# A change to a kernel

A Trainium2 kernel in raw Bass. Each change is traced through the code before it is run; then its result is given, and at the end why.

## The inputs

From the reference program:

~~~python
kernel_name = 'mk_seq_preln_d1_jaxref_r2_9c740d'
~~~

The reference program's inputs, by name, type and shape:

~~~text
L0_attn_x: float32 [8, 1024, 512]
L0_attn_W_DQ: float32 [512, 128]
L0_attn_W_UQ: float32 [128, 512]
L0_attn_W_QR: float32 [128, 256]
L0_attn_W_DKV: float32 [512, 128]
L0_attn_W_UK: float32 [128, 512]
L0_attn_W_UV: float32 [128, 512]
L0_attn_W_KR: float32 [512, 16]
L0_attn_W_O: float32 [512, 512]
L0_ffn_w_gate: float32 [1408, 512]
L0_ffn_w_up: float32 [1408, 512]
L0_ffn_w_down: float32 [512, 1408]
~~~

## The kernel

This version passes the check below. Parts that the changes do not touch are left out, as marked.

~~~python
from contextlib import ExitStack
import numpy as np
import concourse.bass as bass
from concourse import mybir
F32 = mybir.dt.float32
F32R = mybir.dt.float32r
I32 = mybir.dt.int32
U8 = mybir.dt.uint8
ALU = mybir.AluOpType
ACT = mybir.ActivationFunctionType
AX_X = mybir.AxisListType.X
P = 128
BANK = 512
S = 1024
D = 512
HEADS, DH, DR = 16, 32, 16
LAT = 128
DC = D // P
NI = 4
# ... lines 20 to 25 left out
SCALE = 1.0 / float(np.sqrt(np.float32(DH + DR)))
P_MAX = float(np.exp(CLIP * SCALE))
P_MIN = float(np.exp(-CLIP * SCALE))
def rope_tables():
    inv = np.power(np.float32(10000.0), -np.arange(0, DR, 2, dtype=np.float32) / np.float32(DR)).astype(np.float32)
    ang = np.arange(S, dtype=np.float32)[:, None] * inv
    cos, sin = np.cos(ang).T, np.sin(ang).T
    reps = P // (DR // 2)
    turn = np.tile(np.concatenate([-sin, sin]), (P // DR, 1))
    planes = [np.tile(-sin, (reps, 1)), np.tile(cos, (reps, 1)), np.tile(sin, (reps, 1)), turn]
    return np.ascontiguousarray(np.stack(planes).astype(np.float32))
def own(eng, sem, count):
    eng.wait_ge(sem, count)
# ... lines 39 to 43 left out
SCALES_STEPS, ROUND_STEPS = 4, 3
# ... lines 45 to 48 left out
def fp4_scales(dve, x, amax, scale, inv, sem, base):
    dve.tensor_reduce(amax, blocks_of(x), AX_X, ALU.max, apply_absolute_value=True).then_inc(sem, 1)
    own(dve, sem, base + 1)
    dve.tensor_scalar(scale, amax, SIXTH * MAGIC, MIN_SCALE * MAGIC, ALU.mult, ALU.max).then_inc(sem, 1)
    own(dve, sem, base + 2)
    dve.reciprocal(inv, scale).then_inc(sem, 1)
    own(dve, sem, base + 3)
    dve.tensor_scalar(inv, inv, TIES, None, ALU.mult).then_inc(sem, 1)
CODE_ZERO = 64.0
CODE_STEP = float(2 ** 23)
CODES = 4
CONSTANT_BYTES = float(np.frombuffer(bytes([64] * CODES), np.float32)[0])
def fp4_half_scales(dve, x, amax, scale, inv, sem, base):
    dve.tensor_reduce(amax, blocks_of(x), AX_X, ALU.max, apply_absolute_value=True).then_inc(sem, 1)
    own(dve, sem, base + 1)
    dve.tensor_scalar(scale, amax, SIXTH / 2, MIN_SCALE / 2, ALU.mult, ALU.max).then_inc(sem, 1)
    own(dve, sem, base + 2)
    dve.reciprocal(inv, scale).then_inc(sem, 1)
    own(dve, sem, base + 3)
    dve.tensor_scalar(inv, inv, TIES / CODE_STEP, None, ALU.mult).then_inc(sem, 1)
def fp4_round(dve, y, big, tmp, sem, base):
    bits = big.bitcast(I32)
    dve.tensor_scalar(bits, bits, EXPONENT, TOP_MANTISSA, ALU.bitwise_and, ALU.bitwise_or).then_inc(sem, 1)
    own(dve, sem, base + 1)
    dve.scalar_tensor_tensor(out=tmp, in0=big, scalar=1.5, in1=y, op0=ALU.max, op1=ALU.add).then_inc(sem, 1)
    own(dve, sem, base + 2)
    dve.scalar_tensor_tensor(out=y, in0=big, scalar=1.5, in1=tmp, op0=ALU.max, op1=ALU.subtract,
# ... lines 76 to 83 left out
class Front:
    def __init__(self, nc, ctx, t):
        def sb(name, shape, dt=F32):
            return ctx.enter_context(nc.sbuf_tensor("sb_" + name, shape, dt, side="right"))
        def sem(name):
            return ctx.enter_context(nc.semaphore(name))
        self.kq_raw = sb("kq_raw", [P, 2, S])
        self.qr = sb("qr0", [P, S], F32R)
        self.kr_hi, self.kr_lo = (sb(f"kr_{x}0", [P, S], F32R) for x in ("hi", "lo"))
        self.v = sb("v0", [P, S // P, P])
# ... lines 94 to 98 left out
        self.piece_amax, self.piece_scale, self.piece_inv = (sb(f"piece_{x}", [P, WP // QB])
                                                             for x in ("amax", "scale", "inv"))
        self.bound = sb("bound", [P, P])
        self.ones = sb("ones", [P, DH])
        self.s_cst = sem("cst")
        self.raw_loaded = sem("raw_loaded")
        self.loaded = [sem(f"group_loaded{s}") for s in range(2)]
# ... lines 106 to 112 stand in the diff
        for s in range(2):
            for c in range(2):
                sp.dma_start(self.rq_v[s, c, b, :, :, cols], self.r_out[:, half, s, c]).then_inc(self.stored[half], 16)
# ... lines 116 to 120 left out
        sp.dma_start(self.t["wq_all"][n], self.piece_y[:]).then_inc(self.piece_stored, 16)
    def load_raw(self, sp, g):
        for k in range(2):
# ... lines 124 to 133 stand in the diff
    def load_values(self, sp, g, done, v):
        sp.dma_start(v[:], self.t["v"][g].rearrange("(k p) d -> p k d", p=P)).then_inc(done, 16)
def projections(nc, t, B, front):
    with ExitStack() as ctx:
        def sb(name, shape, dt=F32):
            return ctx.enter_context(nc.sbuf_tensor("sb_" + name, shape, dt))
        def sem(name):
            return ctx.enter_context(nc.semaphore(name))
# ... lines 142 to 148 left out
        kr_raw = sb("kr_raw", [P, DC, DR])
# ... lines 150 to 154 left out
        moments = sb("moments", [P, 4, 2])
        vareps = sb("vareps", [P, 4])
        negmean = sb("negmean", [P, 4])
        rstd = sb("rstd", [P, 4])
        shift = sb("shift", [P, 4])
# ... lines 160 to 164 left out
        rope = sb("rope", [P, 4, S])
        turned_kr = sb("turned_kr", [DR, 2, BANK])
# ... lines 167 to 183 left out
        s_rstd = sem("rstd_done")
# ... lines 185 to 202 left out
        kq_v = t["kq"].rearrange("k (b m i) p t -> k b (i p) m t", m=GROUPS, i=NI)
# ... lines 204 to 231 left out
        def _(sp):
# ... lines 233 to 266 left out
            def body(n, b, half, last):
# ... lines 268 to 273 left out
                for s in range(2):
                    for copy in range(2):
                        sp.dma_start(t["kr"][s, b * 2 + copy, :, cols],
                                     kr_out[0:DR, half, s, :]).then_inc(stored[half], 16)
# ... lines 278 to 296 left out
        def _(pool):
            pool.memset(mhalf[:], -0.5).then_inc(s_rstd, 1)
            pool.sem_inc(rope_lo, 2)
            pool.wait_ge(s_rstd, 1)
            def inverse_deviation(m):
# ... lines 302 to 304 left out
                pool.tensor_tensor(rstd[:], vareps[:], mhalf[:], ALU.pow).then_inc(s_rstd, 1)
                own(pool, s_rstd, m * 2 + 2)
                pool.tensor_tensor(shift[:], negmean[:], rstd[:], ALU.mult).then_inc(s_rstd, 1)
# ... lines 308 to 314 left out
            def body(n, b, half, last):
                for k, name in enumerate(("KR", "R")):
# ... lines 317 to 325 left out
                    pool.tensor_tensor(lo, a, hi, ALU.subtract).then_inc(rope_lo, 1)
# ... lines 327 to 330 left out
        def _(act):
            def normalise(m, u):
                act.wait_ge(s_rstd, m * 2 + 3)
                for s in range(2):
                    j = 2 * u + s
                    i = act.activation(xhat[:, u, s, :], xin[:, u, s, :], ACT.Identity, bias=shift[:, j:j + 1],
                                       scale=rstd[:, j:j + 1])
                i.then_inc(xin_free, 1)
# ... lines 339 to 342 left out
            def round_x(u, number, ring_slot):
                act.wait_ge(ps_ready, number + 1)
                src = ring[ring_slot][:].rearrange("p s (c q) -> p s c q", c=DC)
                dst = xt_hi[:, :, u * 256:(u + 1) * 256].rearrange("p c (s q) -> p s c q", s=2)
                for s in range(2):
                    i = act.copy(dst[:, s], src[:, s])
                i.then_inc(act_hi, 1)
# ... lines 350 to 356 left out
            def body(n, b, half, last):
                units = units_of(last)
                act.wait_ge(stored[half], b * STORES1 + STORES1)
                for name in units:
# ... lines 361 to 379 left out
                    if name == ("R" if last else "K1"):
                        act.wait_ge(rope_sum, n * 2 + 1)
                        act.copy(kr_out[0:DR, half, 0, :].bitcast(F32R), turned_kr[:, 0, :]).then_inc(rope_hi, 1)
# ... lines 383 to 387 left out
        def _(dve):
# ... lines 389 to 392 left out
            def row_stats(m):
# ... lines 394 to 399 left out
                for j in range(4):
                    dve.bn_aggr(moments[:, j, :], stats[:, j, :]).then_inc(s_stat, 1)
                own(dve, s_stat, m * 10 + 8)
                if not (isinstance(m, int) and m == 0):
                    dve.wait_ge(s_rstd, m * 2 + 1)
                dve.tensor_scalar(negmean[:], moments[:, :, 0], -1.0, None, ALU.mult).then_inc(s_stat, 1)
                dve.tensor_scalar(vareps[:], moments[:, :, 1], LN_EPS, None, ALU.add).then_inc(s_stat, 1)
            def rest_of_x(u, where, hi_count, free_count):
                dve.wait_ge(act_hi, hi_count)
                src = ring[where][:].rearrange("p s (c q) -> p s c q", c=DC)
                dst = xt_lo[:, :, u * 256:(u + 1) * 256].rearrange("p c (s q) -> p s c q", s=2)
                hi = xt_hi[:, :, u * 256:(u + 1) * 256].rearrange("p c (s q) -> p s c q", s=2)
                for s in range(2):
                    i = dve.tensor_tensor(dst[:, s], src[:, s], hi[:, s].bitcast(F32), ALU.subtract)
                i.then_inc(dve_free, 1)
                if u == 1:
                    own(dve, dve_free, free_count)
                    dve.sem_inc(xt_done, 1)
            row_stats(0)
            dve.wait_ge(s_whi, 1)
            dve.tensor_tensor(w_lo[:, 0:O_KR], w_raw[:, 0:O_KR], w_hi[:, 0:O_KR].bitcast(F32),
                              ALU.subtract).then_inc(s_wlo, 1)
# ... lines 422 to 425 left out
            for parity in range(2):
                dve.tensor_copy(krw[:, :, 8 * parity:8 * parity + 8], kr_raw[:, :, parity:DR:2]).then_inc(s_kr, 1)
                dve.tensor_copy(krw[:, :, 40 - 8 * parity:48 - 8 * parity], kr_raw[:, :, parity:DR:2]).then_inc(s_kr, 1)
# ... lines 429 to 433 left out
            dve.tensor_tensor(w_lo[:, O_KR:NW], w_raw[:, O_KR:NW], w_hi[:, O_KR:NW].bitcast(F32),
                              ALU.subtract).then_inc(s_wlo, 1)
# ... lines 436 to 438 left out
            def quantise_first(n):
# ... lines 440 to 444 left out
                dve.tensor_tensor(y, blocks_of(piece_in[:]), spread(piece_inv[:], WP // QB),
                                  ALU.mult).then_inc(piece_ready, 1)
            def quantise_rest(n):
                own(dve, piece_ready, n + 1)
                dve.tensor_scalar(piece_big[:], piece_y[:], MAGIC, None, ALU.mult).then_inc(piece_magic, 1)
# ... lines 450 to 452 left out
                dve.tensor_tensor(y, y, spread(piece_scale[:], WP // QB), ALU.mult).then_inc(piece_done, 1)
            def body(n, b, half, last):
                units = units_of(last)
                his = [u for u in HI1 if u in units]
                for name in units:
# ... lines 458 to 461 left out
                    if name[0] == "C":
                        k = int(name[1])
                        dve.wait_ge(act_hi, hi_count)
                        dve.tensor_tensor(c_lo[:, k], ps[:, 0], c_hi[:, k].bitcast(F32),
                                          ALU.subtract).then_inc(dve_free, 1)
                    elif name == "KR":
# ... lines 468 to 471 left out
                        dve.tensor_tensor(turned_kr[:, 1, :], ps[32:32 + DR, 0, :], rope[32:32 + DR, 3, pos],
                                          ALU.mult).then_inc(dve_free, 1)
                    elif name == "R":
# ... lines 475 to 479 left out
                        dve.tensor_tensor(turned[:, 1], ps[:, 1, :].unsqueeze(1).to_broadcast([P, 2, BANK]),
                                          rope[:, 0:2, pos], ALU.mult).then_inc(dve_free, 1)
                        if not last:
                            quantise_rest(n)
                    elif name[0] == "X":
                        rest_of_x(int(name[1]), slot(units, name), hi_count,
# ... lines 486 to 553 left out
            blocks(pe, body)
RING2 = 3
PROBS = 6
# ... lines 557 to 563 stand in the diff
TOTAL = "total"
DENOMS = [0, 1, 2, 3, 8, 9, 10, 11, TOTAL]
DENOMS_AT = {3: [0], 4: [1], 5: [2], 6: [3], 9: [8], 11: [9]}
# ... lines 567 to 576 left out
CHUNK = 2 * NI * S // P
class Ahead:
    def __init__(self, nc, ctx, t):
        def sb(name, shape, dt=F32):
            return ctx.enter_context(nc.sbuf_tensor("sb_" + name, shape, dt))
        def sem(name):
            return ctx.enter_context(nc.semaphore(name))
        self.ident = sb("ident3", [P, P])
        self.x1 = sb("x1", [P, 4, D])
# ... lines 586 to 611 left out
        self.inv_v = t["dinv"].rearrange("a p c -> (a p c)").rearrange("(b g i j q) -> b j i g q", g=GROUPS, i=NI, q=P,
# ... lines 613 to 621 left out
    def load_x(self, sp, b, j):
        i = j % 2
        b, j = (b + 1, j - TILES) if j >= TILES else (b, j)
        sp.dma_start(self.x1[:, j % 4, :], self.x_v[b, j]).then_inc(self.x_loaded[i], 16)
    def load_inverse(self, sp, b, j):
        b, j = (b + 1, j - TILES) if j >= TILES else (b, j)
        for i in range(NI):
            sp.dma_start(self.inv_in[i * DH:(i + 1) * DH],
                         self.inv_v[b, j, i].unsqueeze(0).to_broadcast([DH, GROUPS, P])).then_inc(self.inv_loaded, 16)
    def divide_tile(self, pool, i, inverses, loads):
# ... lines 632 to 634 left out
        pool.tensor_tensor(at, at, self.inv_in[:], ALU.mult).then_inc(self.at_divided, 1)
# ... lines 636 to 644 left out
def attention(nc, t, B, front, ahead):
    with ExitStack() as ctx:
        def sb(name, shape, dt=F32):
            return ctx.enter_context(nc.sbuf_tensor("sb_" + name, shape, dt))
        def sem(name):
            return ctx.enter_context(nc.semaphore(name))
# ... lines 651 to 653 left out
        split0 = [sb(f"{x}0", [P, S], F32R) for x in ("k_hi", "k_lo", "q_hi", "q_lo")]
        split1 = [sb(f"{x}1", [P, S], F32R) for x in ("k_hi", "k_lo", "q_hi", "q_lo")]
        low_probs = sb("probs", [P, PROBS - 2, NI, BANK])
# ... lines 657 to 659 left out
        qr = [front.qr, sb("qr1", [P, S], F32R)]
        kr_hi = [front.kr_hi, sb("kr_hi1", [P, S], F32R)]
        kr_lo = [front.kr_lo, sb("kr_lo1", [P, S], F32R)]
        v_sb = [front.v, sb("v1", [P, S // P, P])]
# ... lines 664 to 679 left out
        loaded = front.loaded
# ... lines 681 to 692 left out
        dn_v = t["dn"].rearrange("a p c -> (a p c)").rearrange("(g i q) -> g i q", i=NI, q=S)
# ... lines 694 to 706 left out
        def following(it2, s):
# ... lines 708 to 722 left out
        def _(sp):
            def load_raw(it2, s):
                g = it2 * 2 + s
                sp.wait_ge(raw_split, g * 2 + 2)
# ... lines 727 to 736 stand in the diff
                sp.wait_ge(w_done, it2 + 1)
                sp.dma_start(t["wq_all"][2 * B + it2], w_sb[:]).then_inc(w_stored, 16)
            def store(it2, s, half):
# ... lines 740 to 743 left out
                sp.dma_start(dn_v[it2 * 2 + s, :, half * BANK:(half + 1) * BANK],
                             d_sb[0:P:DH, :]).then_inc(d_stored[half], 16)
# ... lines 746 to 753 left out
            def body(it2, s, first, last):
                if not first:
                    store(*preceding(it2, s), 1)
                    if not last:
                        sp.wait_ge(pv_done, step_no(it2, s, 0) + PROBS)
                        load(*following(it2, s))
# ... lines 760 to 766 left out
                if last:
                    sp.dma_start(ahead.ident[:], t["ident"]).then_inc(ahead.s_id, 16)
                    sp.dma_start(ahead.x1[:], t["W_O"].rearrange("(c p) n -> p c n", p=P)).then_inc(ahead.s_wo, 16)
# ... lines 770 to 796 left out
        def _(pool):
            ahead.divide_tile(pool, 0, 16 * NI, 16)
        @block.scalar
        def _(act):
# ... lines 801 to 811 left out
            def exponentials(it2, s, k, first, between=None):
# ... lines 813 to 826 left out
                for pair in range(2):
                    act.wait_ge(sc_ready, number * 2 + (pair + 1))
                    act.activation(probs(k)[:, 2 * pair:2 * pair + 2, off:BANK],
                                   scores[(2 * k + pair) % RING2][:, :, off:BANK], ACT.Exp,
                                   scale=SCALE).then_inc(sc_free, 1)
# ... lines 832 to 844 left out
            def body(it2, s, first, last):
                for k in range(NS):
# ... lines 847 to 864 left out
                    if last and 7 <= k < 7 + GROUPS:
                        if k == 7:
                            act.wait_ge(ahead.s_wo, 16)
                        act.copy(ahead.wo_hi[:, k - 7], ahead.x1[:, k - 7]).then_inc(ahead.s_wo_hi, 1)
# ... lines 869 to 873 left out
        def _(dve):
# ... lines 875 to 903 left out
            def rest_of_raw(it2, s, k):
                dve.wait_ge(raw_rounded, it2 * 4 + (s * 2 + k + 1))
                dve.tensor_tensor((k_lo, q_lo)[k][s][:], kq_raw[:, k], (k_hi, q_hi)[k][s][:].bitcast(F32),
                                  ALU.subtract).then_inc(raw_split, 1)
# ... lines 908 to 911 left out
            def rest_of_wo(c):
                dve.wait_ge(ahead.s_wo_hi, c + 1)
                dve.tensor_tensor(ahead.wo_lo[:, c], ahead.x1[:, c], ahead.wo_hi[:, c].bitcast(F32),
                                  ALU.subtract).then_inc(ahead.s_wo_lo, 1)
            def body(it2, s, first, last):
# ... lines 917 to 920 left out
                for k in range(NS):
# ... lines 922 to 948 left out
                    elif k == 10 and s == 1:
                        add_sums(it2, s, 1)
                        own(dve, w_rounded, rounded + 2)
                        dve.scalar_tensor_tensor(out=w_sb[:], in0=w_big[:], scalar=1.5, in1=w_tmp[:], op0=ALU.max,
                                                 op1=ALU.subtract, reverse1=True).then_inc(w_rounded, 1)
                    elif k == 3:
# ... lines 955 to 957 left out
                        dve.tensor_scalar(w_inv[:], w_inv[:], TIES, None, ALU.mult).then_inc(w_scaled, 1)
# ... lines 959 to 976 left out
                    elif k == 11 and s == 0:
# ... lines 978 to 981 left out
                        dve.tensor_tensor(w, blocks_of(w_in[:]), spread(w_inv[:], WP // QB), ALU.mult).then_inc(w_y, 1)
                    elif k == 11:
                        own(dve, w_rounded, rounded + 3)
                        dve.tensor_tensor(w, w, spread(w_scale[:], WP // QB), ALU.mult).then_inc(w_done, 1)
# ... lines 986 to 989 left out
        def _(pe):
            pe.sem_inc(pv_done, PROBS)
            pe.wait_ge(s_cst, 3)
            for n in range(WARM_UP):
                pe.matmul(ps_d[0:DH, 0:DH], ones[:], bound[:, 0:DH], start=True, stop=True)
            def score(it2, s, k):
                number = step_no(it2, s, k)
                half, j, off = STEPS[k]
                if k == 0:
                    pe.wait_ge(loaded[s], it2 * LOADS2 + LOADS2)
# ... lines 1000 to 1002 left out
                rounds = [(k_hi, q_hi), (k_lo, q_hi), (k_hi, q_lo), (kr_hi, qr), (kr_lo, qr)]
                pe.wait_ge(sc_free, number * 2 + 2)
                for n, (key, query) in enumerate(rounds):
                    for i in range(NI):
                        rows = slice(DH * i, DH * i + DH)
# ... lines 1008 to 1011 left out
            def weigh(it2, s, k):
# ... lines 1013 to 1018 left out
                for i in range(NI):
                    rows = slice(DH * i, DH * i + DH)
# ... lines 1021 to 1023 left out
            def denominators(it2, s, k):
# ... lines 1025 to 1035 left out
                for i in range(NI):
                    mm = pe.matmul(ps_d[DH * i:DH * i + DH, off:BANK], ones[:], src[:, i, off:BANK], start=start,
# ... lines 1038 to 1040 left out
            def body(it2, s, first, last):
                for k in range(NS):
                    if k + 1 < NS:
                        score(it2, s, k + 1)
                    elif not last:
                        score(*following(it2, s), 0)
                    if k > 0:
                        weigh(it2, s, k - 1)
                    elif not first:
# ... lines 1050 to 1064 left out
TILES = S // P
UNROLL3 = 4
PREP_SLOTS = 7
# ... lines 1068 to 1074 stand in the diff
            return ctx.enter_context(nc.sbuf_tensor("sb_" + name, shape, dt))
        def sem(name):
            return ctx.enter_context(nc.semaphore(name))
        ring = [ctx.enter_context(nc.psum_tensor(f"p3_ring{i}", [P, 2, BANK], F32)) for i in range(RING3 - 1)]
        ring.append(ahead.ps_od)
        ident, x1, at_in, stage = ahead.ident, ahead.x1, ahead.at_in, ahead.stage
# ... lines 1081 to 1084 left out
        tiles = B * S // P
        bodies = tiles // UNROLL3
        xq = sb("xq", [P, D])
        x_big = sb("x_big", [P, D])
        xt_hi, xt_lo = (sb(f"xq_{x}", [P, DC, P], F32R) for x in ("hi", "lo"))
        last_o, last_d = xq, x_big
# ... lines 1091 to 1104 left out
        code_zero = sb("code_zero", [P, 1])
        ht_hi, ht_lo = (sb(f"ht_{x}", [P, FC, P], F32R) for x in ("hi", "lo"))
        stats = sb("stats3", [P, 6])
# ... lines 1108 to 1113 stand in the diff
        all_denoms = B * GROUPS * len(DENOMS)
        h_inv = sb("h_inv", [P, F // QB])
        h_scale = sb("h_scale", [P, 3 * (P // CODES)])
# ... lines 1117 to 1119 left out
        last_stored = sem("last_stored")
        ps_ready = sem("p3_ps_ready")
        ps_free = sem("p3_ps_free")
        ln_steps = sem("ln_steps")
        stats_seen = sem("stats_seen")
# ... lines 1125 to 1130 stand in the diff
        h_scaled = sem("h_scaled")
        h_y = sem("h_y")
        h_magic = sem("h_magic")
        h_round = sem("h_round")
# ... lines 1135 to 1137 left out
        constants = sem("ffn_constants")
# ... lines 1139 to 1150 left out
        def exists(q, r):
            return not isinstance(q, int) or 0 <= q * UNROLL3 + r < tiles
# ... lines 1153 to 1165 left out
        def count(q, r, each, plus=0):
            return q * (UNROLL3 * each) + (r * each + plus)
# ... lines 1168 to 1182 left out
        last_dn = t["dn"].rearrange("a p c -> (a p c)").rearrange("(g i q) -> g i q", i=NI, q=S)[B * GROUPS - 1, :, BANK:S]
# ... lines 1184 to 1206 left out
        def _(sp):
            def store(b, j):
# ... lines 1209 to 1212 left out
                sp.dma_start(out_v[b, j], x1[:, r % 4, :]).then_inc(stored[r % 4], 16)
            def by_blocks(sc):
                return sc.rearrange("c (a r) -> a c r", r=P // CODES)
            def store_x_scale(q, r):
                sp.wait_ge(x_turned_done, count(q, r, 1, 1))
                sp.dma_start(by_blocks(x_sc), x_turned[:]).then_inc(x_scale_stored, 16)
            def spread_x_scale(q, r):
                sp.wait_ge(x_scale_stored, count(q, r, 16, 16))
                sp.dma_start(x_spread[:], x_sc.unsqueeze(1).to_broadcast([P // CODES, CODES, P])
                             ).then_inc(x_spread_loaded, 16)
            def spread_h_scale(q, r, s):
                sp.wait_ge(h_turned_done, count(q, r, 3, s + 1))
                sp.dma_start(by_blocks(h_sc[s]), h_turned[:, s]).then_inc(h_scale_stored, 16)
                sp.wait_ge(h_scale_stored, count(q, r, 48, 16 * s + 16))
                if s < 2:
                    sp.dma_start(h_spread[s], h_sc[s].unsqueeze(1).to_broadcast([P // CODES, CODES, P])
                                 ).then_inc(h_spread_loaded[0], 16)
                else:
                    for c in range(3):
                        blocks = h_sc[s, c * P // QB:(c + 1) * P // QB]
                        sp.dma_start(h_spread[s][:, c, :], blocks.unsqueeze(1).to_broadcast([P // QB, QB, P])
                                     ).then_inc(h_spread_loaded[1], 16)
            sp.wait_ge(ahead.s_wo_lo, GROUPS)
            ahead.load_x(sp, 0, 0)
            for n in range(PREP_SLOTS, len(jobs)):
                earlier = [m for m in range(n) if slot_of(m) == slot_of(n)]
# ... lines 1239 to 1247 stand in the diff
                    sp.dma_start(t["at"][B * GROUPS - 1, :, BANK:S], last_o[:]).then_inc(last_stored, 16)
                    sp.wait_ge(d_copied, 1)
                    sp.dma_start(last_dn, last_d[0:P:DH, :]).then_inc(last_stored, 16)
            sp.wait_ge(ps_free, number(0, -1, "WO") + RING3 + 1)
            sp.wait_ge(last_stored, 32)
# ... lines 1253 to 1257 left out
            def body(b, j):
                q, r = b * HALF + j // UNROLL3, j % UNROLL3
                if exists(q, r + 2):
                    sp.wait_ge(stored[(r + 2) % 4], count(q, (r + 2) // 4 * 4, 4, 16))
                    ahead.load_x(sp, b, j + 2)
# ... lines 1263 to 1276 stand in the diff
                    sp.wait_ge(ahead.chunk_inverted, 2 * B)
                    ahead.store_chunk(sp, 2 * B - 1)
# ... lines 1279 to 1290 left out
            for i in range(4):
                sp.wait_ge(stored[i], 16 * (bodies + 1))
# ... lines 1293 to 1299 stand in the diff
                pool.sem_inc(stored[i], 16)
            def divide(q, r):
                ahead.divide_tile(pool, r % 2, count(q, r, 16 * NI, 16 * NI), count(q, r // 2 * 2, 8, 16))
            def rest_of_attention(q, r):
# ... lines 1304 to 1311 stand in the diff
                pool.wait_ge(h_scaled, count(q, r, 3 * SCALES_STEPS, (s + 1) * SCALES_STEPS))
                pool.tensor_tensor(x, x, spread(h_inv[:, a // QB:b // QB], (b - a) // QB), ALU.mult).then_inc(h_y, 1)
            def rest_of_x(q, r):
                pool.wait_ge(x_hi, count(q, r, 1, 1))
                pool.tensor_tensor(xt_lo[:], x_values, xt_hi[:].bitcast(F32), ALU.subtract).then_inc(x_rest, 1)
            def rest_of_hidden(q, r, j):
                a, b = HT_CHUNKS[j]
                pool.wait_ge(ht_rounded, count(q, r, 2, j + 1))
                pool.tensor_tensor(ht_lo[:, a:b], values(j), ht_hi[:, a:b].bitcast(F32), ALU.subtract).then_inc(ht_rest, 1)
            divide(0, 1)
            inverse_deviation(0, 0)
            rest_of_attention(0, 1)
            rest_of_x(0, 0)
# ... lines 1325 to 1346 stand in the diff
        @block.scalar
        def _(act):
            def round_attention(q, r):
                act.wait_ge(ahead.at_divided, count(q, r, 1, 1))
# ... lines 1351 to 1358 stand in the diff
            def magic_h(q, r, s):
                a, b = SLICES[s]
                act.wait_ge(h_y, count(q, r, 3, s + 1))
                if not (flags(q, r)[0] and s < 2):
                    act.wait_ge(h_round, count(q, r, 3 * ROUND_STEPS, (s - 1) * ROUND_STEPS))
                act.mul(h_big[:, h_slot(r, s), 0:b - a], h[:, a:b], MAGIC).then_inc(h_magic, 1)
# ... lines 1365 to 1368 left out
            def code_x(q, r):
                act.wait_ge(x_chain, count(q, r, X_STEPS, X_STEPS))
                act.activation(x_codes[:].bitcast(U8), xq[:], ACT.Identity, bias=code_zero[:],
                               scale=CODE_STEP).then_inc(x_coded, 1)
            def code_hidden(q, r, s):
                a, b = SLICES[s]
                act.wait_ge(h_round, count(q, r, 3 * ROUND_STEPS, (s + 1) * ROUND_STEPS))
                if s < 2:
                    out, codes = h_codes[s].bitcast(U8), h[:, a:b]
                else:
                    out = bytes_of(h_codes[s])[:, 0:(b - a) // P]
                    codes = h[:, a:b].rearrange("p (c q) -> p c q", q=P)
                act.activation(out, codes, ACT.Identity, bias=code_zero[:], scale=CODE_STEP).then_inc(h_coded, 1)
            def round_x(q, r, it):
                act.wait_ge(ps_free, number(*it, "XT") + RING3 + 1)
                act.copy(xt_hi[:], x_values).then_inc(x_hi, 1)
            def round_hidden(q, r, j):
                a, b = HT_CHUNKS[j]
                act.wait_ge(ps_free, number(q, r, f"HT{j}") + RING3 + 1)
                act.copy(ht_hi[:, a:b], values(j)).then_inc(ht_rounded, 1)
# ... lines 1389 to 1395 stand in the diff
            for n in range(GATE_JOBS):
                round_job(n)
                if n == 0:
                    act.copy(last_o[:], ring[3][:, 0]).then_inc(o_copied, 1)
# ... lines 1400 to 1418 stand in the diff
                        round_job(n)
# ... lines 1420 to 1445 stand in the diff
                round_hidden(bodies - 1, UNROLL3, j)
        @block.vector
        def _(dve):
# ... lines 1449 to 1452 left out
            def residual(q, r, it):
                ps = read_out(*it, "WO")
                dve.wait_ge(ahead.x_loaded[r % 2], count(q, r // 2 * 2, 8, 16))
                x = x1[:, r % 4, :]
                dve.tensor_tensor(x, ps[:, 0, :], x, ALU.add).then_inc(ps_free, 1)
                own(dve, ps_free, number(*it, "WO") + RING3 + 1)
                dve.bn_stats(stats[:], x).then_inc(ln_steps, 1)
                own(dve, ln_steps, count(q, r, 3, 1))
                dve.sem_inc(stats_seen, 1)
                dve.bn_aggr(moments[:], stats[:]).then_inc(ln_steps, 1)
                own(dve, ln_steps, count(q, r, 3, 2))
# ... lines 1464 to 1480 stand in the diff
                return dve.scalar_tensor_tensor(out=out, in0=bytes_of(words)[:, 0:out.shape[1]],
                                                scalar=CODE_ZERO, in1=scales, op0=ALU.subtract, op1=ALU.mult)
            def shared(scales):
                return scales.unsqueeze(1).to_broadcast([P, CODES, P])
            def decode_x(q, r, it):
                dve.wait_ge(x_spread_loaded, count(q, r, 16, 16))
                words = read_out(*it, "XT")[:, 0, 0:P]
                decode(x_values, words, shared(x_spread[:])).then_inc(ps_free, 1)
            def hidden(q, r, s):
                a, b = SLICES[s]
                ps = ring[where(q, r, f"G{s}")]
                dve.wait_ge(silu_done, count(q, r, 3, s + 1))
                dve.tensor_tensor(h[:, a:b], ps[:, 1, 0:b - a], h[:, a:b], ALU.mult).then_inc(ps_free, 1)
                own(dve, ps_free, number(q, r, f"G{s}") + RING3 + 1)
                n = slice(a // QB, b // QB)
                fp4_half_scales(dve, h[:, a:b], amax[:, 0:(b - a) // QB], h_scale[:, n], h_inv[:, n], h_scaled,
                                count(q, r, 3 * SCALES_STEPS, s * SCALES_STEPS))
                dve.transpose(h_turned[:, s], h_scale[:, s * P // CODES:(s + 1) * P // CODES]).then_inc(h_turned_done, 1)
            def round_hidden(q, r, s):
                a, b = SLICES[s]
                dve.wait_ge(h_magic, count(q, r, 3, s + 1))
                fp4_round(dve, h[:, a:b], h_big[:, h_slot(r, s), 0:b - a], h[:, a:b], h_round,
                          count(q, r, 3 * ROUND_STEPS, s * ROUND_STEPS))
            def decode_hidden(q, r, j):
                dve.wait_ge(h_spread_loaded[j], count(q, r - 1, (32, 48)[j], (32, 48)[j]))
                ps = read_out(q, r, f"HT{j}")
                if j == 0:
                    for s in range(2):
                        i = decode(h_values[:, CODES * s:CODES * s + CODES], ps[:, 0, s * P:s * P + P],
                                   shared(h_spread[s]))
                else:
                    i = decode(rest_q, ps[:, 0, 0:P], h_spread[2])
                i.then_inc(ps_free, 1)
            def result(q, r):
                ps = read_out(q, r + 1, "DN")
                x = x1[:, r % 4, :]
                dve.tensor_tensor(x, ps[:, 0, :], x, ALU.add).then_inc(ps_free, 1)
            def rest_of_job(n):
# ... lines 1519 to 1536 stand in the diff
                first = flags(q, r)[0]
                if following:
                    residual(q, r + 1, (q, r))
                if exists(q, r - 1):
                    decode_hidden(q, r, 0)
                if first:
                    for n in range(GATE_JOBS, 24):
                        rest_of_job(n)
                if following:
                    x_to_y(q, r + 1)
                if first:
# ... lines 1548 to 1569 stand in the diff
                if first:
                    dve.wait_ge(ahead.chunk_loaded, 16 * 2 * B)
                    ahead.invert_chunk(dve)
            iterations(dve, body)
            for j in range(2):
                decode_hidden(bodies - 1, UNROLL3, j)
            result(bodies - 1, 3)
        @block.tensor
        def _(pe):
# ... lines 1579 to 1582 left out
            def project(q, r, it):
                ps = start(*it, "WO")
                pe.wait_ge(at_rest, count(q, r, 1, 1))
# ... lines 1586 to 1591 left out
            def gate_up(q, r, s):
                a0, b0 = SLICES[s]
                ps = start(q, r, f"G{s}")
                if s == 0:
                    pe.wait_ge(x_rest, count(q, r, 1, 1))
# ... lines 1597 to 1608 left out
            def turn_x(q, r, it):
                ps = start(*it, "XT")
                pe.wait_ge(x_coded, count(q, r, 1, 1))
                pe.transpose(ps[:, 0, 0:P], x_codes[:], ident[:]).then_inc(ps_ready, 1)
            def turn_hidden(q, r, j):
                ps = start(q, r, f"HT{j}")
                pe.wait_ge(h_coded, count(q, r - 1, 3, 2 + j))
# ... lines 1616 to 1618 left out
            def down(q, r):
                ps = start(q, r + 1, "DN")
                pe.wait_ge(ht_rest, count(q, r, 2, 2))
# ... lines 1622 to 1640 left out
            pe.wait_ge(ahead.s_id, 16)
            pe.wait_ge(ahead.s_wo_lo, GROUPS)
            for n in range(GATE_JOBS):
# ... lines 1644 to 1650 stand in the diff
                following = exists(q, r + 1)
                if following:
                    project(q, r + 1, (q, r))
                for s in range(3):
                    if s < 2 and exists(q, r - 1):
                        turn_hidden(q, r, s)
                    gate_up(q, r, s)
                if following:
                    turn_x(q, r + 1, (q, r))
                if exists(q, r - 1):
# ... lines 1661 to 1665 left out
def latent_attention_block(nc, x, w_dq, w_uq, w_qr, w_dkv, w_uk, w_uv, w_kr, w_o, w_all, ident, rope, out):
    B = x.shape[0]
    def scratch(name, shape):
# ... lines 1669 to 1675 stand in the diff
             h_sc=scratch("h_sc", (3, P // CODES, P)), wq_all=scratch("wq_all", w_all.shape))
    with ExitStack() as ctx:
# ... lines 1678 to 1704 left out
~~~

## The check

Each version is built for the chip and then run in the instruction-level simulator with its race detector on. The run must end, and the outputs must be finite and agree with the reference within bounds. A version can fail by a data race, a semaphore race, a deadlock, NaN or inf, wrong values, a read of memory that it has not written, or a refusal by the build. The simulator fills memory that was never written with NaN and refuses most reads of bytes that still belong to an earlier tile. The race detector takes semaphore waits and drains, with what follows from them, as order. Queue order serves between TensorE's matmuls and transposes, except in the row-tile case below; on another engine it does not order a compute instruction's write after an earlier compute instruction's read, whatever the distance. It also counts as data races, when nothing orders them, two engines on one PSUM bank and 32-partition quadrant, reads included; two matmuls from different row tiles of one tiling mode into one bank and quadrant; and two Pool instructions in which different Q7 cores both read or both write the same 16 partitions, the cores being counted from each operand's start partition. A wait on an engine's compute instruction covers its earlier compute instructions. Most reads of SBUF or PSUM bytes last written under another tensor's name are refused, padding included.

## Change 1, to the kernel above

~~~diff
--- before.py
+++ after.py
@@ -106,7 +106,7 @@
         self.stored = [sem(f"stored{h}") for h in range(2)]
         self.piece_stored = sem("piece_stored")
         self.t = t
-        self.rq_v = t["rq"].rearrange("s (b h) (c f) t -> s c b h f t", h=HEADS, c=2)
+        self.rq_v = t["rq"].rearrange("(b h) s (c f) t -> s c b h f t", h=HEADS, c=2)
         self.v_v = t["v"].rearrange("(b g) (t p) d -> b t p g d", g=GROUPS, p=P)
     def store_rope(self, sp, b, half):
         cols = slice(half * BANK, (half + 1) * BANK)
@@ -124,10 +124,8 @@
             sp.dma_start(self.kq_raw[:, k], self.t["kq"][k, bass.ds(g * NI, NI)].rearrange("i p t -> (i p) t")
                          ).then_inc(self.raw_loaded, 16)
     def load_queries(self, sp, g, done, qr):
-        for i in range(NI):
-            for hl in range(2):
-                sp.dma_start(qr[DH * i + DR * hl:DH * i + DR * hl + DR].bitcast(F32),
-                             self.t["rq"][hl, g * NI + i]).then_inc(done, 16)
+        sp.dma_start(qr[:].bitcast(F32), self.t["rq"][bass.ds(g * NI, NI)].rearrange("i s f t -> (i s f) t")
+                     ).then_inc(done, 16)
     def load_key(self, sp, hl, it2, done, kr):
         sp.dma_start(kr[:].bitcast(F32), self.t["kr"][hl, it2].unsqueeze(0).to_broadcast([P // DR, DR, S])
                      ).then_inc(done, 16)
@@ -557,7 +555,7 @@
 HALF = S // BANK
 STEPS = [(half, j, max(0, P * (j - 4 * half))) for half in range(HALF) for j in range(4 * half + 4)]
 NS = len(STEPS)
-LOADS2 = 11 * 16
+LOADS2 = 4 * 16
 SUMS = [(4, 5), (6, 7)]
 TOTAL_STEP = NS - 1
 WARM_UP = 32
@@ -727,10 +725,10 @@
                 front.load_raw(sp, g)
             def load(it2, s):
                 g = it2 * 2 + s
-                front.load_queries(sp, g, loaded[s], qr[s])
                 for hl, kr in enumerate((kr_hi, kr_lo)):
                     front.load_key(sp, hl, it2, loaded[s], kr[s])
                 front.load_values(sp, g, loaded[s], v_sb[s])
+                front.load_queries(sp, g, loaded[s], qr[s])
             def load_piece(it2):
                 sp.dma_start(w_in[:], t["w_all"][2 * B + it2]).then_inc(w_loaded, 16)
             def store_piece(it2):
@@ -1068,7 +1066,7 @@
 GATE_JOBS = 2 * FC
 SLICES = [(0, 512), (512, 1024), (1024, F)]
 HT_CHUNKS = [(0, 8), (8, FC)]
-X_STEPS = 1 + SCALES_STEPS + 1 + ROUND_STEPS
+X_STEPS = SCALES_STEPS + 1 + ROUND_STEPS
 def feed_forward(nc, t, B, ahead):
     with ExitStack() as ctx:
         def sb(name, shape, dt=F32):
@@ -1108,6 +1106,9 @@
         moments = sb("moments3", [P, 2])
         vareps = sb("vareps3", [P, 1])
         rstd = sb("rstd3", [P, 1])
+        shift = sb("shift3", [P, 1])
+        negmean = sb("negmean3", [P, 1])
+        minus = sb("minus_one", [P, 1])
         mhalf = sb("mhalf3", [P, 1])
         amax, x_scale, x_inv = (sb(f"x_{n}", [P, D // QB]) for n in ("amax", "scale", "inv"))
         all_weighed = PROBS + B * GROUPS * NS
@@ -1125,6 +1126,7 @@
         result_seen = sem("result_seen")
         s_rstd = sem("rstd3_done")
         x_chain = sem("x_chain")
+        x_normed = sem("x_normed")
         x_magic = sem("x_magic")
         x_hi = sem("x_hi")
         silu_done = sem("silu_done")
@@ -1239,9 +1241,9 @@
                 if earlier:
                     sp.wait_ge(turned, earlier[-1] + 1)
                 ahead.load_job(sp, n, slot(n))
-                if n == 15:
+                if n == 18:
                     store_x_scale(0, 0)
-                if n == 18:
+                if n == 20:
                     spread_x_scale(0, 0)
                 if n == 11:
                     sp.wait_ge(o_copied, 1)
@@ -1263,14 +1265,15 @@
                 if exists(q, r + 3):
                     sp.wait_ge(ps_free, number(q, r, "WO") + RING3 + 1)
                     ahead.load_tile(sp, b, j + 3)
+                if exists(q, r + 1):
+                    store_x_scale(q, r + 1)
+                    spread_x_scale(q, r + 1)
+                for s in range(2):
+                    spread_h_scale(q, r, s)
                 if exists(q, r + 3):
                     sp.wait_ge(ahead.at_divided, count(q, r, 1, 3))
                     ahead.load_inverse(sp, b, j + 3)
-                if exists(q, r + 1):
-                    store_x_scale(q, r + 1)
-                    spread_x_scale(q, r + 1)
-                for s in range(3):
-                    spread_h_scale(q, r, s)
+                spread_h_scale(q, r, 2)
                 if exists(q, r - 1):
                     store(b, j - 1)
                 if isinstance(b, int) and (b, j) == (0, 1):
@@ -1293,7 +1296,9 @@
         @block.gpsimd
         def _(pool):
             pool.memset(mhalf[:], -0.5).then_inc(s_rstd, 1)
+            pool.memset(minus[:], -1.0).then_inc(constants, 1)
             pool.wait_ge(s_rstd, 1)
+            pool.wait_ge(constants, 1)
             pool.memset(code_zero[:], CODE_ZERO).then_inc(constants, 1)
             pool.memset(h_scale[:, F // QB:], 1.0).then_inc(constants, 1)
             for i in range(4):
@@ -1304,8 +1309,12 @@
                 pool.wait_ge(at_rounded, count(q, r, 1, 1))
                 pool.tensor_tensor(at_lo[:], at_in[:, r % 2], at_hi[:].bitcast(F32), ALU.subtract).then_inc(at_rest, 1)
             def inverse_deviation(q, r):
+                pool.wait_ge(ln_steps, count(q, r, 3, 2))
+                pool.tensor_tensor(negmean[:], moments[:, 0:1], minus[:], ALU.mult).then_inc(s_rstd, 1)
                 pool.wait_ge(ln_steps, count(q, r, 3, 3))
                 pool.tensor_tensor(rstd[:], vareps[:], mhalf[:], ALU.pow).then_inc(s_rstd, 1)
+                own(pool, s_rstd, count(q, r, 3, 3))
+                pool.tensor_tensor(shift[:], negmean[:], rstd[:], ALU.mult).then_inc(s_rstd, 1)
             def hidden_y(q, r, s):
                 a, b = SLICES[s]
                 x = blocks_of(h[:, a:b])
@@ -1325,22 +1334,25 @@
             def body(q, r):
                 if exists(q, r + 1):
                     inverse_deviation(q, r + 1)
+                if exists(q, r - 1):
+                    if exists(q, r + 1):
+                        pool.wait_ge(x_chain, count(q, r + 1, X_STEPS, SCALES_STEPS + 1))
+                    rest_of_hidden(q, r - 1, 0)
+                hidden_y(q, r, 0)
+                pool.wait_ge(h_round, count(q, r, 3 * ROUND_STEPS, ROUND_STEPS))
+                if exists(q, r - 1):
+                    rest_of_hidden(q, r - 1, 1)
                 if exists(q, r + 2):
                     divide(q, r + 2)
-                if exists(q, r - 1):
-                    rest_of_hidden(q, r - 1, 0)
                 if flags(q, r)[0]:
                     pool.wait_ge(ps_ready, number(q, r, "G1") + 1)
                     pool.memset(h_codes[2], CONSTANT_BYTES).then_inc(constants, 1)
-                hidden_y(q, r, 0)
+                hidden_y(q, r, 1)
+                if exists(q, r + 1):
+                    rest_of_x(q, r + 1)
+                hidden_y(q, r, 2)
                 if exists(q, r + 2):
                     rest_of_attention(q, r + 2)
-                if exists(q, r - 1):
-                    rest_of_hidden(q, r - 1, 1)
-                hidden_y(q, r, 1)
-                hidden_y(q, r, 2)
-                if exists(q, r + 1):
-                    rest_of_x(q, r + 1)
             iterations(pool, body)
             for j in range(2):
                 rest_of_hidden(bodies - 1, 3, j)
@@ -1351,8 +1363,11 @@
                 if exists(q, r - 1):
                     act.wait_ge(ps_ready, number(q, r - 2, "WO") + 1)
                 act.copy(at_hi[:], at_in[:, r % 2]).then_inc(at_rounded, 1)
+            def normalise(q, r):
+                act.wait_ge(s_rstd, count(q, r, 3, 4))
+                act.activation(xq[:], x1[:, r % 4, :], ACT.Identity, bias=shift[:], scale=rstd[:]).then_inc(x_normed, 1)
             def magic_x(q, r):
-                act.wait_ge(x_chain, count(q, r, X_STEPS, 1 + SCALES_STEPS + 1))
+                act.wait_ge(x_chain, count(q, r, X_STEPS, SCALES_STEPS + 1))
                 if exists(q, r - 1):
                     act.wait_ge(x_rest, count(q, r, 1))
                 act.mul(x_big[:], xq[:], MAGIC).then_inc(x_magic, 1)
@@ -1389,7 +1404,7 @@
             def round_job(n):
                 act.wait_ge(turned, n + 1)
                 act.copy(split_at(n)[0], job_out(n)).then_inc(hi, 1)
-            act.wait_ge(constants, 2)
+            act.wait_ge(constants, 3)
             act.wait_ge(ahead.pv_done, all_weighed)
             act.wait_ge(ahead.denoms_done, all_denoms)
             act.copy(last_d[:], ring[3][:, 1]).then_inc(d_copied, 1)
@@ -1400,19 +1415,25 @@
                 if n == 5:
                     round_attention(0, 1)
                 if n == 8:
+                    act.wait_ge(last_stored, 32)
+                    normalise(0, 0)
+                if n == 11:
                     magic_x(0, 0)
-                if n == 11:
+                if n == 14:
                     code_x(0, 0)
-                if n == 18:
+                if n == 20:
                     round_x(0, 0, (0, -1))
             def body(q, r):
                 first = flags(q, r)[0]
+                following = exists(q, r + 1)
+                if following:
+                    normalise(q, r + 1)
                 if exists(q, r - 1):
                     round_hidden(q, r, 0)
                 if first:
                     for n in range(GATE_JOBS, 25):
                         round_job(n)
-                if exists(q, r + 1):
+                if following:
                     magic_x(q, r + 1)
                 if first:
                     for n in range(25, FIRST_LATE):
@@ -1420,26 +1441,26 @@
                 silu_of(q, r, 0)
                 if exists(q, r - 1):
                     round_hidden(q, r, 1)
-                if exists(q, r + 1) and not first:
-                    code_x(q, r + 1)
                 if first:
                     for n in range(FIRST_LATE, len(jobs)):
                         round_job(n)
                         if n == 30:
                             code_x(q, r + 1)
+                magic_h(q, r, 0)
+                if following and not first:
+                    code_x(q, r + 1)
                 silu_of(q, r, 1)
-                magic_h(q, r, 0)
+                code_hidden(q, r, 0)
                 if exists(q, r + 2):
                     round_attention(q, r + 2)
                 silu_of(q, r, 2)
-                code_hidden(q, r, 0)
                 magic_h(q, r, 1)
+                if following:
+                    round_x(q, r + 1, (q, r))
                 magic_h(q, r, 2)
-                if exists(q, r + 1):
-                    round_x(q, r + 1, (q, r))
                 code_hidden(q, r, 1)
                 if first:
-                    act.wait_ge(constants, 3)
+                    act.wait_ge(constants, 4)
                 code_hidden(q, r, 2)
             iterations(act, body)
             for j in range(2):
@@ -1464,17 +1485,14 @@
                 dve.tensor_scalar(vareps[:], moments[:, 1:2], LN_EPS, None, ALU.add).then_inc(ln_steps, 1)
             def x_to_y(q, r):
                 n = count(q, r, X_STEPS)
-                dve.wait_ge(s_rstd, count(q, r, 1, 2))
-                dve.tensor_scalar(xq[:], x1[:, r % 4, :], moments[:, 0:1], rstd[:], ALU.subtract,
-                                  ALU.mult).then_inc(x_chain, 1)
-                own(dve, x_chain, n + 1)
-                fp4_half_scales(dve, xq[:], amax[:], x_scale[:], x_inv[:], x_chain, n + 1)
-                own(dve, x_chain, n + 1 + SCALES_STEPS)
+                dve.wait_ge(x_normed, count(q, r, 1, 1))
+                fp4_half_scales(dve, xq[:], amax[:], x_scale[:], x_inv[:], x_chain, n)
+                own(dve, x_chain, n + SCALES_STEPS)
                 dve.transpose(x_turned[:], x_scale[:]).then_inc(x_turned_done, 1)
                 x = blocks_of(xq[:])
                 dve.tensor_tensor(x, x, spread(x_inv[:], D // QB), ALU.mult).then_inc(x_chain, 1)
             def x_to_q(q, r):
-                n = count(q, r, X_STEPS, 2 + SCALES_STEPS)
+                n = count(q, r, X_STEPS, 1 + SCALES_STEPS)
                 dve.wait_ge(x_magic, count(q, r, 1, 1))
                 fp4_round(dve, xq[:], x_big[:], xq[:], x_chain, n)
             def decode(out, words, scales):
@@ -1519,18 +1537,17 @@
                 d_hi, d_lo = split_at(n)
                 dve.wait_ge(hi, n + 1)
                 dve.tensor_tensor(d_lo, job_out(n), d_hi.bitcast(F32), ALU.subtract).then_inc(lo, 1)
-            dve.wait_ge(constants, 2)
+            dve.wait_ge(constants, 3)
             dve.tensor_tensor(at_lo[:], at_in[:, 0], at_hi[:].bitcast(F32), ALU.subtract).then_inc(at_rest, 1)
             for n in range(GATE_JOBS):
                 rest_of_job(n)
                 if n == 3:
                     residual(0, 0, (0, -1))
-                if n == 5:
-                    dve.wait_ge(last_stored, 32)
+                if n == 8:
                     x_to_y(0, 0)
-                if n == 9:
+                if n == 12:
                     x_to_q(0, 0)
-                if n == 17:
+                if n == 19:
                     decode_x(0, 0, (0, -1))
             def body(q, r):
                 following = exists(q, r + 1)
@@ -1548,22 +1565,22 @@
                     for n in range(24, FIRST_LATE):
                         rest_of_job(n)
                 hidden(q, r, 0)
+                if exists(q, r - 1):
+                    decode_hidden(q, r, 1)
                 if first:
                     for n in range(FIRST_LATE, 30):
                         rest_of_job(n)
                 if following:
                     x_to_q(q, r + 1)
-                if exists(q, r - 1):
-                    decode_hidden(q, r, 1)
                 if first:
                     for n in range(30, len(jobs)):
                         rest_of_job(n)
+                round_hidden(q, r, 0)
                 hidden(q, r, 1)
-                round_hidden(q, r, 0)
                 hidden(q, r, 2)
-                round_hidden(q, r, 1)
                 if following:
                     decode_x(q, r + 1, (q, r))
+                round_hidden(q, r, 1)
                 round_hidden(q, r, 2)
                 if exists(q, r - 1):
                     result(q, r - 1)
@@ -1644,7 +1661,7 @@
                 turn_weights(n)
                 if n == 3:
                     project(0, 0, (0, -1))
-                if n == 13:
+                if n == 16:
                     turn_x(0, 0, (0, -1))
             pe.wait_ge(lo, GATE_JOBS)
             def body(q, r):
@@ -1669,7 +1686,7 @@
         return nc.dram_tensor(name, shape, F32, kind="Internal").ap()
     t = dict(x=x, W_DQ=w_dq, W_UQ=w_uq, W_QR=w_qr, W_DKV=w_dkv, W_UK=w_uk, W_UV=w_uv, W_KR=w_kr, W_O=w_o,
              w_all=w_all, ident=ident, rope=rope, out=out,
-             kq=scratch("kq", (2, B * HEADS, DH, S)), rq=scratch("rq", (2, B * HEADS, DR, S)),
+             kq=scratch("kq", (2, B * HEADS, DH, S)), rq=scratch("rq", (B * HEADS, 2, DR, S)),
              kr=scratch("kr", (2, 2 * B, DR, S)), v=scratch("v", (B * GROUPS, S, P)),
              at=scratch("at", (B * GROUPS, P, S)), dn=scratch("dn", (2 * B, P, CHUNK)),
              dinv=scratch("dinv", (2 * B, P, CHUNK)), x_sc=scratch("x_sc", (P // CODES, P)),
~~~

### Trace

**Step 1. Hunks in order.**
- `rq_v`: the DRAM scratch `rq` now has its head axis first.
- `load_queries`: eight DMAs into `qr` become one.
- `LOADS2`: 11*16 becomes 4*16.
- `load`: queries are issued last.
- `X_STEPS`: 9 becomes 8.
- New tiles `shift`, `negmean`, `minus`; new semaphore `x_normed`.
- SP prep: the x-scale store and spread move to n==18 and n==20. SP body: x scales come first, `load_inverse` sits between h spreads 1 and 2.
- Pool: `minus` memset, three-step `inverse_deviation`, reordered body with two added waits.
- ACT: new `normalise`, `constants` thresholds 3 and 4, reordered body.
- DVE: `x_to_y` loses its normalisation; prep points and body order change.
- PE: `turn_x` moves to n==16. Scratch `rq` becomes (B*HEADS, 2, DR, S).

**Step 2. rq layout.** The store indexes `self.rq_v[s, c, b, :, :, cols]`. The pattern `(b h) s (c f) t -> s c b h f t` yields h=16, f=8, t=512, so head b*16+h, part s, row c*8+f is written. The load takes four heads and flattens `i s f` with strides 32*S, 16*S, S, one uniform row step. Row i*32+s*16+f is the former `DH * i + DR * hl` plus f. All 128 rows of `qr` are covered, with matching shape [128, 1024].

**Step 3. Load counts.** Does 64 match? Two keys, one values and one queries DMA make four, each +16. PE waits `it2 * LOADS2 + LOADS2`, the full count of all four, so issue order is immaterial. Group 0's loads, issued from left-out lines, go through the same helper as far as the print shows. The SP wait on `pv_done` precedes all of `load`, so moving queries last loosens nothing.

**Step 4. s_rstd and constants.** The `mhalf` memset makes `s_rstd` 1. For tile N, negmean brings 3N+2, pow 3N+3, shift 3N+4. `own(pool, s_rstd, count(q, r, 3, 3))` is 3N+3 and covers both inputs of shift; ACT waits 3N+4. `constants`: `minus` gives 1, Pool waits 1, then 2 and 3; ACT and DVE wait 3. The `h_codes[2]` memset gives 4 and ACT waits 4. All increments come from Pool.

**Step 5. Statistics reuse.** Negmean waits `ln_steps` 3N+2, after bn_aggr, and pow waits 3N+3. Can tile N+1 overwrite `moments`, `vareps`, `negmean`, `rstd` or `shift` too soon? DVE's `x_to_y(N)` waits `x_normed` N+1, which follows ACT's read of shift and rstd, hence Pool's reads. `residual(N+1)` comes later on DVE, and Pool waits on its `ln_steps`. Every write is ordered after every read.

**Step 6. normalise writing xq.** It reads `x1[:, r % 4, :]`, ordered by residual → `ln_steps` → `s_rstd`. The earlier reader of `xq` is ACT's own `code_x`, and queue order does not serve there. The chain is `x_coded` → `turn_x` → `decode_x` → `ps_free` → ACT's `round_x`, which waits before the next body's normalise. For tile 0, `xq` is also `last_o`; `act.wait_ge(last_stored, 32)` covers both DMA reads and protects `x_big` as well. If `x_values` overlaps these (its definition is left out), Pool's `rest_of_x` precedes the next `inverse_deviation` in Pool order, which `s_rstd` covers.

**Step 7. x_chain arithmetic.** Base 8N: scales 1..4, multiply 5, round 6..8. `magic_x` and Pool wait 8N+5, `code_x` waits 8N+8, and the round base is 8N+5. The reduction waits `x_normed`, and the in-place multiply follows `own` at n+4, past the reduce read. These agree.

**Step 8. Prep deadlock.** ACT at n==8 waits `last_stored`: SP reaches n==11 needing only earlier turned jobs. It also needs `s_rstd` 4, from `residual(0,0)` after DVE's n==3. DVE n==8 needs `x_normed`, given after `round_job(8)`. ACT n==11 needs DVE n==8; DVE n==12 needs ACT n==11; ACT n==14 needs DVE n==12; PE n==16 needs ACT n==14. SP n==18 needs `x_turned` from DVE n==8; SP n==20 feeds `decode_x` after DVE n==19; ACT `round_x` at n==20 follows that. XT now stays in its slot across jobs 17..19, against 14..17 before. The slot mapping of jobs is left out, but each wait points backwards.

**Step 9. Steady body, middle tile r.** DVE: residual(r+1), HT0, x_to_y, hidden0, HT1, x_to_q, round0, hidden1, hidden2, decode_x, round1, round2, result. Its PSUM frees are WO, HT0, G0, HT1, G1, G2, XT, DN, the PE order, so counter waits stay right.
ACT's normalise needs only residual and Pool. round_hidden0 needs HT0. magic_x needs x_to_y. silu0 feeds hidden0. round_hidden1 needs HT1, before DVE's round0. magic_h0 needs hidden_y0, then code_x needs x_to_q. code_hidden0 needs DVE round0, which needs magic_h0. round_attention needs divide(r+2).
Pool reaches that divide after `h_round` 9N+3 and `ht_rounded`, both already reachable. Its inverse was loaded in SP body r-1. silu2 then feeds hidden2. Pool's `rest_of_x` stands before hidden_y2: `round_x` needs decode_x, which follows hidden2 on DVE and needs code_x, PE and the spread, none needing hidden_y2. magic_h2 comes after round_x. No cycle.

**Step 10. SP body.** x scales need x_to_y; h spreads 0 and 1 need hidden0 and hidden1. Neither needs `load_inverse(r+3)`. `at_divided` N+3 still guards `inv_in`. `h_turned`, `h_sc` and `h_spread` are reused only after DVE's `decode_hidden` waits on the prior spreads; slice 2 by the HT1 wait before hidden2.

**Step 11. Moved writes.** magic_h0 now precedes silu1: might `h_big` overlap staging in the first body? Its allocation is left out. ACT's `round_job` has waited `turned` for every job by then, so transposes of staging are over. Slot reuse waits 9N-3, 9N, 9N+3. code_hidden0 follows silu1, hence G1, after `turn_hidden` read the old codes. `xt_lo` and `xt_hi` are written after `turn_x`, behind gate_up 2. `ht_lo` is written behind HT0, after the previous `down`.

**Step 12. First and last bodies.** First: ACT finishes all late jobs with `code_x` at n==30; DVE's x_to_q precedes its job 30. Pool's hidden_y0 no longer waits on G1, and the memset's G1 wait is met by PE. Last: the absent x work is skipped under `exists` on every engine.

**Step 13. Legality and values.** The Trainium skill's ScalarE page gives `func(scale * in + bias)` with [128,1] operands, which normalise uses. The new Pool operands are [P,1] SBUF slices. `x*rstd - mean*rstd` equals the former result up to fp32 rounding, which may flip a rare code at a tie.

**Step 14. Forecast.** No fault appears. The riskiest new access is ACT's write of `xq` by normalise, closed by `act.wait_ge(ps_free, number(*it, "XT") + RING3 + 1)` and, for tile 0, by `act.wait_ge(last_stored, 32)`. Residual doubt rests on left-out aliases and job slots. A pass is expected.

Verdict before the run: it passes the check (chance of passing: 83 in 100).

### Result

The version passed the check. It also gave the right result on a Trainium2 chip.

## Why change 1 passed

A near version failed with a data race:

~~~text
RaceCondition: Single-core race (core 0)
READ(sb_stage) without proper synchronization with prior op WRITE(sb_stage) which is DVE instruction #1564, but this READ is only synchronized with DVE instructions through #1563.
Prior Instruction I-8176 : DVE TensorTensor wait:S[silu_done]>=3 out=[dt.float32@sb_stage_set+1024:[[3584, 128], [1, 384]]] in=[dt.float32@p3_ring1_set+512:[[1024, 128], [1, 384]], dt.float32@sb_stage_set+1024:[[3584, 128], [1, 384]]] op=AluOpType.mult  update:S[p3_ps_free]++1
[cut]
~~~

From that version to this one (the hunks that bear on the fault; 6 others are left out):

~~~diff
--- before.py
+++ after.py
@@ -1562,7 +1565,7 @@
                     for n in range(24, FIRST_LATE):
                         rest_of_job(n)
+                hidden(q, r, 0)
                 if exists(q, r - 1):
                     decode_hidden(q, r, 1)
-                hidden(q, r, 0)
                 if first:
                     for n in range(FIRST_LATE, 30):
@@ -1575,7 +1578,7 @@
                 round_hidden(q, r, 0)
                 hidden(q, r, 1)
+                hidden(q, r, 2)
                 if following:
                     decode_x(q, r + 1, (q, r))
-                hidden(q, r, 2)
                 round_hidden(q, r, 1)
                 round_hidden(q, r, 2)
~~~

The riskiest thing that the change's reordering of DVE's body could disturb is the order in which DVE frees PSUM. `p3_ps_free` only counts, and `hidden` uses it as its own fence: `own(dve, ps_free, number(q, r, f"G{s}") + RING3 + 1)`. That threshold means "this multiply is done" only if DVE frees in the order PE fills: WO, HT0, G0, HT1, G1, G2, XT, DN.

The near version ran `decode_x` before `hidden(q, r, 2)`. XT's free then supplied the count meant for G2, so the fence could pass before the multiply ended. The message shows that multiply as #1564: `silu_done>=3`, 384 columns at offset 1024, `p3_ps_free` +1. The late read is covered only through #1563. The reader is likely the `tensor_reduce` opening `fp4_half_scales`, and #1563 likely the `decode_x` operation; the message names neither.

`decode_hidden(q, r, 1)` before `hidden(q, r, 0)` swaps HT1 and G0 in the same way, but not in the first tile, where HT1 is absent; the message reports no failure of that swap.

This version puts `hidden(q, r, 2)` before `decode_x` and `hidden(q, r, 0)` before `decode_hidden(q, r, 1)`. The kernel before the change kept the same order. The counting rule comes from the code. The VectorE page says the DRAIN does not make such a same-engine read safe.

The trace in hindsight. Step 9 decided it: "Its PSUM frees are WO, HT0, G0, HT1, G1, G2, XT, DN, the PE order, so counter waits stay right." Recounted against both bodies, that holds, and it is exactly what the near version broke. Step 14 ranked the `xq` write as riskiest, though its `XT` fence itself depends on that free order. Steps 3, 6, 8 and 11 leaned partly on left-out lines: the first loads, the `x_values` alias, the job slots and the `h_big` allocation. The simulator pass shows no failure there in the run made. The chip's right result settles that the Pool operands and ScalarE normalisation work there, and that step 13's rounding difference stayed harmless in that run.

To carry over. When consumers that increment one counting semaphore are reordered, compare their new order with the numbering that the waits assume, including an engine's waits on its own increments.
